# A change to a kernel

A Trainium2 kernel in raw Bass. Each change is traced through the code before it is run; then its result is given, and at the end why.

## The inputs

From the reference program:

~~~python
kernel_name = 'mk_gnn_ffn_d1_gnn_r8_0d0028'
~~~

The reference program's inputs, by name, type and shape:

~~~text
x: float32 [1250, 512]
src: int32 [20000]
dst: int32 [20000]
L0_gnn_W_l: float32 [512, 512]
L0_gnn_b_l: float32 [512]
L0_gnn_W_r: float32 [512, 512]
L0_gnn_gamma: float32 [512]
L0_gnn_beta: float32 [512]
L0_ffn_gate_w: float32 [4, 512]
L0_ffn_gate_b: float32 [4]
L0_ffn_ln1_w: float32 [4, 512]
L0_ffn_ln1_b: float32 [4, 512]
L0_ffn_in_proj_w: float32 [4, 1536, 512]
L0_ffn_in_proj_b: float32 [4, 1536]
L0_ffn_out_proj_w: float32 [4, 512, 512]
L0_ffn_out_proj_b: float32 [4, 512]
L0_ffn_ln2_w: float32 [4, 512]
L0_ffn_ln2_b: float32 [4, 512]
L0_ffn_mlp_w1: float32 [4, 256, 512]
L0_ffn_mlp_b1: float32 [4, 256]
L0_ffn_mlp_w2: float32 [4, 512, 256]
L0_ffn_mlp_b2: float32 [4, 512]
~~~

## The kernel

This version passes the check below. Parts that the changes do not touch are left out, as marked.

~~~python
from contextlib import ExitStack
import concourse.bass as bass
from concourse import mybir
F32 = mybir.dt.float32
F16 = mybir.dt.float16
I32 = mybir.dt.int32
ALU = mybir.AluOpType
ACT = mybir.ActivationFunctionType
AX = mybir.AxisListType
N = 1250
D = 512
P = 128
TT = 125
NT = N // TT
NB = 5
BW = N // NB
# ... lines 17 to 26 stand in the diff
LW = NB * LB
DS = D + 5
# ... lines 29 to 32 left out
HD = D // H
# ... lines 34 to 49 left out
FAR = -30000.0
# ... lines 51 to 67 left out
    first = nx // 6 if nx > 4 else nx // 4
# ... lines 69 to 78 left out
def program(nc, x, src, dst, gnn_w, gnn_par, gate_w, gate_b, ew, epar_d, erow, out):
    stack = ExitStack()
    with stack:
        def sem(name):
            return stack.enter_context(nc.semaphore(name))
        def sb(name, shape, dt, where=None):
            return (where or stack).enter_context(nc.sbuf_tensor(name, shape, dt))
# ... lines 86 to 89 left out
        ident = sb("ident", [P, P], F32)
        nblocks = sb("nblocks", [1, NE], I32)
        slots = sb("slots", [TT, NT, 2], I32)
        first_n = sb("first_n", [P, NE], F32)
# ... lines 94 to 130 stand in the diff
        half = sb("half", [P, NT], F32, gnn)
        rstd = sb("rstd", [P, NT], F32, gnn)
        bn6 = sb("bn6", [P, KC, NB, 6], F32, gnn)
        bnmv = sb("bnmv", [P, KC, 2], F32, gnn)
# ... lines 135 to 143 stand in the diff
        ident_h = sb("ident_h", [P, P], F16)
        q_hi = sb("q_hi", [P, 2, LW], F16)
        k_hi = sb("k_hi", [P, 2, LW], F16)
# ... lines 147 to 167 left out
        before = sb("before", [TT, 2, NE, NT], F32, route)
# ... lines 169 to 212 left out
        pp, sbk, stb, pvb = banks[0:2], banks[2:4], banks[4:6], banks[6:8]
        s_x = [sem(f"s_xin{t}") for t in range(NT)]
        s_edges = sem("s_edges")
        s_gw = sem("s_gw")
# ... lines 217 to 250 stand in the diff
        s_hT = sem("s_hT")
        s_bn = sem("s_bn")
        s_bnr = sem("s_bnr")
# ... lines 254 to 260 stand in the diff
        s_routed = sem("s_routed")
        s_epar = sem("s_epar")
        s_ep = sem("s_ep")
        s_pair = sem("s_pair")
        s_idle = sem("s_idle")
# ... lines 266 to 271 left out
        s_nr = [sem(f"s_nr{b}") for b in range(NB)]
# ... lines 273 to 322 left out
        s_rpch = sem("s_rpch")
        s_logit = sem("s_logit")
# ... lines 325 to 333 stand in the diff
        def _(sp):
            def load_piece(e, p):
                if isinstance(e, int):
                    if p >= WB:
                        sp.wait_ge(s_elo, p - WB + 1)
                    rows_of_e = ew[e:e + 1, :, :]
                else:
                    rows_of_e = ew[bass.ds(nc.s_assert_within(e, 0, NE - 1), 1), :, :]
# ... lines 342 to 357 stand in the diff
            sp.dma_start(gate[:, :], gate_w.partition_broadcast(TT)).then_inc(s_gate, 16)
            sp.dma_start(gate_bias[:, :], gate_b.partition_broadcast(TT)).then_inc(s_gate, 16)
            for p in range(QKV_P):
                load_piece(0, p)
            sp.wait_ge(s_marks, 1)
            sp.dma_start(marks_dram, marks[:, :, :, :]).then_inc(s_marksout, 16)
            sp.wait_ge(s_x2out, 16 * NT)
            sp.wait_ge(s_marksout, 16)
            sp.wait_ge(s_scat, 16 * (2 * NT + 2 * NE))
            sp.sem_inc(s_routed, 1)
            sp.dma_start(epar[:, :, :], epar_d).then_inc(s_epar, 16)
            sp.wait_ge(s_nblocks, 1)
            sp.wait_ge(s_econst, 9)
# ... lines 371 to 392 left out
            with sp.Fori(0, NE) as e:
                sp.wait_ge(s_fin, e + 1)
# ... lines 395 to 399 left out
        def _(pool):
            def low_weights(e, p):
                cols = slice(p * WP, (p + 1) * WP)
                pool.wait_ge(s_ehi, e * NWP + (p + 1))
                nc.gpsimd.tensor_tensor(w16[:, 1, cols], w_stage[:, p % WB, :], w16[:, 0, cols],
# ... lines 405 to 452 stand in the diff
            nc.gpsimd.memset(minus_half[:, :], -0.5).then_inc(s_rpch, 1)
            nc.gpsimd.memset(tri[:, :], 1.0).then_inc(s_rpch, 1)
            nc.gpsimd.memset(ones_r[:, :], 1.0).then_inc(s_tri, 1)
            nc.gpsimd.iota(list0[:, :, :], pattern=[[LIST, NE], [0, NT]], base=0, channel_multiplier=0,
                           allow_small_or_imprecise_dtypes=True).then_inc(s_tri, 1)
            nc.gpsimd.iota(pad_iota[:, :, :], pattern=[[LIST, NE], [P, 2]], base=0, channel_multiplier=1,
                           allow_small_or_imprecise_dtypes=True).then_inc(s_tri, 1)
            nc.gpsimd.iota(pos[:, :], pattern=[[1, LW]], base=0, channel_multiplier=0,
                           allow_small_or_imprecise_dtypes=True).then_inc(s_tri, 1)
            pool.wait_ge(s_rpch, 2)
            nc.gpsimd.affine_select(out=tri[:, :], in_=tri[:, :], compare_op=ALU.is_gt, fill=0.0,
                                    base=0, pattern=[[1, TT]], channel_multiplier=-1).then_inc(s_tri, 1)
            pool.wait_ge(s_rmv, 1)
            nc.gpsimd.tensor_tensor(rrstd[:, :], rmv[:, :, 1], minus_half[:, :], ALU.pow).then_inc(s_rr, 1)
            nc.gpsimd.memset(zeros[:, :], 0.0).then_inc(s_zero, 1)
            nc.gpsimd.iota(rows[:, :, D + 4], pattern=[[TT, NT]], base=-int(NOT_A_ROW), channel_multiplier=1,
                           allow_small_or_imprecise_dtypes=True).then_inc(s_rr, 1)
# ... lines 470 to 508 left out
            def expert_pool(e, nb):
# ... lines 510 to 571 left out
                pool.sem_inc(s_given, 1)
                for r in (taken, normed, summed, added, gathered):
                    r.settle()
            with nc.gpsimd.Fori(0, NE) as e:
                nb_e = nc.gpsimd.value_load(nblocks[0:1, bass.ds(e, 1)], min_val=1, max_val=NB)
                for nb in range(1, NB + 1):
                    with nc.gpsimd.If(nb_e == nb):
                        expert_pool(e, nb)
        @block.scalar
        def _(act):
# ... lines 582 to 633 stand in the diff
                                     scale=scale[:, c:c + 1]).then_inc(s_relu, 1)
# ... lines 635 to 641 left out
            act.sem_inc(s_taken, 2)
            act.sem_inc(s_exp, 2)
            filled = Tally(act, "act_filled", 0)
            split = Tally(act, "act_split", 2)
            divided = Tally(act, "act_divided", 1)
            act.sem_inc(s_on, 2)
# ... lines 648 to 660 left out
            def expert_act(e, nb):
# ... lines 662 to 740 left out
                for k in range(2 * ns):
                    hc, s = k // ns, k % ns
                    cn = spans[s][1]
                    act.wait_ge(s_pp, filled.at(k + 1))
                    act.wait_ge(s_split, split.at(k - 1))
                    nc.scalar.activation(t32[:, k % 2, 0:cn], pp[k % 2][:, 0:cn], ACT.Gelu,
                                         bias=ep[:, B1 + hc:B1 + hc + 1]).then_inc(s_taken, 1)
# ... lines 748 to 752 left out
            with nc.scalar.Fori(0, NE) as e:
                nb_e = nc.scalar.value_load(nblocks[0:1, bass.ds(e, 1)], min_val=1, max_val=NB)
                for nb in range(1, NB + 1):
                    with nc.scalar.If(nb_e == nb):
                        expert_act(e, nb)
# ... lines 758 to 846 stand in the diff
                if t >= 2:
                    pe.wait_ge(s_x2, t - 1)
# ... lines 849 to 855 left out
            nc.tensor.matmul(banks[0][0:TT, 0:2 * NE * NT], tri[:, :], members, start=True, stop=True).then_inc(s_pref, 1)
            nc.tensor.matmul(banks[1][:, 0:2 * NE * NT], ones_r[:, :], members, start=True, stop=True).then_inc(s_tot, 1)
# ... lines 858 to 865 left out
            split = Tally(pe, "pe_split", 2)
# ... lines 867 to 1043 left out
        def _(dve):
            chain = [0]
            def link(ins):
# ... lines 1047 to 1137 stand in the diff
            link(last)
            nc.vector.tensor_scalar(bnmv[:, :, 1], bnmv[:, :, 1], EPS, None, ALU.add).then_inc(s_bn, 1)
            dve.wait_ge(s_bnr, 1)
            link(nc.vector.tensor_tensor(scale[:, :], bnr[:, :], par[:, 1, :], ALU.mult))
            link(nc.vector.tensor_tensor(shift[:, :], bnmv[:, :, 0], scale[:, :], ALU.mult))
# ... lines 1143 to 1152 stand in the diff
                    last = nc.vector.bn_stats(rst6[:, t, :], src_rows(t)).then_inc(s_rst, 1)
# ... lines 1154 to 1157 left out
                nc.vector.tensor_scalar(rmv[:, :, 1], rmv[:, :, 1], EPS, None, ALU.add).then_inc(s_rmv, 1)
                dve.wait_ge(s_rr, stage * 2 + 1)
            dve.wait_ge(s_x2, NT)
            row_stats(lambda t: x2[:, t, :], 0)
            for t in range(NT):
                nc.vector.tensor_scalar(rows[:, t, 0:D], x2[:, t, :], rmv[:, t, 0:1], rrstd[:, t:t + 1],
                                        ALU.subtract, ALU.mult).then_inc(s_xf, 1)
# ... lines 1165 to 1488 left out
def kernel(**inputs):
# ... lines 1490 to 1495 left out
    def by_chunk(w):
        w = w.transpose(0, 2, 1)
        return w.reshape(NE, -1, P, w.shape[2]).transpose(0, 2, 1, 3).reshape(NE, P, -1)
# ... lines 1499 to 1506 stand in the diff
        'gate_w': a['L0_ffn_gate_w'],
        'gate_b': a['L0_ffn_gate_b'].reshape(1, NE),
# ... lines 1509 to 1525 left out
~~~

## The check

Each version is built for the chip and then run in the instruction-level simulator with its race detector on. The run must end, and the outputs must be finite and agree with the reference within bounds. A version can fail by a data race, a semaphore race, a deadlock, NaN or inf, wrong values, a read of memory that it has not written, or a refusal by the build. The simulator fills memory that was never written with NaN and refuses most reads of bytes that still belong to an earlier tile.

## Change 1, to the kernel above

~~~diff
--- before.py
+++ after.py
@@ -17,10 +17,14 @@
 KC = D // P
 E_EDGES = 20000
 NCH = E_EDGES // TT
-G = 8
+G = 2
 NG = NCH // G
-GS = 5
-GH = G // 2
+NEST = 16
+RING = 4
+NA = N + 2
+ROWS16 = 112
+Y_EARLY = 5
+Y_BESIDE = ((5, 6, 7), (8, 9))
 EPS = 1e-5
 NE = 4
 LB = 256
@@ -94,37 +98,36 @@
         x2_mem = sb("x2_mem", [P, NTL * DS], F32)
         x2 = x2_mem[0:TT, 0:NT * D].rearrange("p (t d) -> p t d", t=NT)
         w_raw = x2_mem[:, 0:2 * KC * D]
+        x2_rows = x2_mem[0:TT, 0:NT * D]
         banks = [stack.enter_context(nc.psum_tensor(f"bank{i}", [P, 512], F32)) for i in range(8)]
         gnn = ExitStack()
         big = sb("big", [P, NT * D], F32, gnn)
         xn = big[0:TT, :].rearrange("p (t d) -> p t d", t=NT)
         h_gnn = big[:, 0:KC * N].rearrange("p (c n) -> p c n", c=KC)
-        xn_hi = sb("xn_hi", [TT, NT, D], F16, gnn)
-        xn_lo = sb("xn_lo", [TT, NT, D], F16, gnn)
         xnT_hi = sb("xnT_hi", [P, KC, N], F16, gnn)
         xnT_lo = sb("xnT_lo", [P, KC, N], F16, gnn)
+        y_hi = sb("y_hi", [TT, NT, D], F16, gnn)
+        y_lo = sb("y_lo", [TT, NT, D], F16, gnn)
         at_hi = sb("at_hi", [TT, NT, N], F16, gnn)
         at_lo = sb("at_lo", [TT, NT, N], F16, gnn)
-        onehot = sb("onehot", [P, 2 * KC * N], F16, gnn)
-        oh_src = onehot[0:TT, :].rearrange("p (v g n) -> p v g n", v=2, g=GH)
-        agg = onehot[:, :].rearrange("p (h c n) -> p h c n", h=2, c=KC)
-        oh_dst = sb("oh_dst", [TT, 2, GH, TT], F16, gnn)
+        oh_src = sb("oh_src", [TT, RING, G, NA], F16, gnn)
+        oh_dst = sb("oh_dst", [TT, RING, G, TT], F16, gnn)
         iota = sb("iota", [TT, N], F16, gnn)
-        edge_i = sb("edge_i", [TT, 2, NCH], I32, gnn)
-        edge = sb("edge", [TT, 2, NCH], F32, gnn)
-        a_row = sb("a_row", [TT, 2, N], F32, gnn)
-        a_turn = sb("a_turn", [TT, 2, 4 * TT], F32, gnn)
+        edge_i = sb("edge_i", [TT, 2, G, NG], I32, gnn)
+        edge = sb("edge", [TT, 2, G, 2 * NG], F32, gnn)
+        a_row = sb("a_row", [TT, NA], F32, gnn)
+        a_turn = sb("a_turn", [TT, 3, 4 * TT], F32, gnn)
         w_hi = sb("w_hi", [P, 2, KC, D], F16, gnn)
         w_lo = sb("w_lo", [P, 2, KC, D], F16, gnn)
         par = sb("par", [P, 3, KC], F32, gnn)
-        span = sb("span", [P, 2, NG], F32, gnn)
-        span_all = sb("span_all", [P, 2, NG], F32, gnn)
-        tile0 = sb("tile0", [1, NT, NG], F32, gnn)
-        meet_f = sb("meet_f", [1, 2, NT, NG], F32, gnn)
+        reach = sb("reach", [NG, 2], F32, gnn)
+        tile_lo = sb("tile_lo", [NG, NT], F32, gnn)
+        g_up = sb("g_up", [NG, 1], F32, gnn)
+        g_down = sb("g_down", [NG, 1], F32, gnn)
+        meet_f = sb("meet_f", [NG, 2, NT], F32, gnn)
+        meet_v = sb("meet_v", [NG, 2, NT], F32, gnn)
+        meet_c = sb("meet_c", [2 * NT, 1], F32, gnn)
         meets = sb("meets", [1, 2, NT], I32, gnn)
-        edge_to = sb("edge_to", [1, 2, NT], F32, gnn)
-        g1 = sb("g1", [1, NG], F32, gnn)
-        ones_h = sb("ones_h", [TT, P], F16, gnn)
         zrow = sb("zrow", [1, 640], F16, gnn)
         st6 = sb("st6", [P, NT, 6], F32, gnn)
         mv = sb("mv", [P, NT, 2], F32, gnn)
@@ -135,9 +138,8 @@
         bnr = sb("bnr", [P, KC], F32, gnn)
         scale = sb("scale", [P, KC], F32, gnn)
         shift = sb("shift", [P, KC], F32, gnn)
-        rc = sb("rc", [P, 2, BW], F32, gnn)
-        agg_f = sb("agg_f", [P, 2, BW], F32, gnn)
-        x_again = sb("x_again", [TT, 2, D], F32, gnn)
+        rc = sb("rc", [TT, 2], F32, gnn)
+        minus_one = sb("minus_one", [TT, 1], F32, gnn)
         gnn.close()
         w_stage = sb("w_stage", [P, WB, WP], F32)
         w16 = sb("w16", [P, 2, WCOLS], F16)
@@ -217,34 +219,38 @@
         s_par = sem("s_par")
         s_id = sem("s_id")
         s_const = sem("s_const")
+        s_ones = sem("s_ones")
         s_mv = sem("s_mv")
         s_rstd = sem("s_rstd")
         s_xn = sem("s_xn")
-        s_xhi = sem("s_xhi")
-        s_xlo = sem("s_xlo")
         s_whi = sem("s_whi")
         s_wlo = sem("s_wlo")
         s_xt = sem("s_xt")
         s_xthi = sem("s_xthi")
         s_xtlo = sem("s_xtlo")
-        s_span = sem("s_span")
-        s_span_all = sem("s_span_all")
+        s_y1 = sem("s_y1")
+        s_yhi = sem("s_yhi")
+        s_ylo = sem("s_ylo")
+        s_edge = sem("s_edge")
+        s_edgeT = sem("s_edgeT")
+        s_reach = sem("s_reach")
+        s_meetv = sem("s_meetv")
+        s_meetT = sem("s_meetT")
+        s_meetc = sem("s_meetc")
+        s_meetR = sem("s_meetR")
         s_meets = sem("s_meets")
         s_dch = sem("s_dch")
-        s_oh = [sem(f"s_oh{v}") for v in range(2)]
-        s_ohused = [sem(f"s_ohused{v}") for v in range(2)]
+        s_oh = sem("s_oh")
+        s_ohused = sem("s_ohused")
         s_arow = sem("s_arow")
         s_acopy = sem("s_acopy")
+        s_rc0 = sem("s_rc0")
+        s_rc1 = sem("s_rc1")
+        s_gw1 = sem("s_gw1")
+        s_ascale = sem("s_ascale")
         s_at = sem("s_at")
         s_athi = sem("s_athi")
         s_atlo = sem("s_atlo")
-        s_cnt = sem("s_cnt")
-        s_rc = sem("s_rc")
-        s_sum = sem("s_sum")
-        s_aggf = sem("s_aggf")
-        s_agghi = sem("s_agghi")
-        s_agglo = sem("s_agglo")
-        s_rc0 = sem("s_rc0")
         s_st = sem("s_st")
         s_bn6 = sem("s_bn6")
         s_h = sem("s_h")
@@ -254,7 +260,7 @@
         s_scale = sem("s_scale")
         s_relu = sem("s_relu")
         s_back = sem("s_back")
-        s_xagain = [sem(f"s_xagain{i}") for i in range(2)]
+        s_xagain = sem("s_xagain")
         s_x2 = sem("s_x2")
         s_x2out = sem("s_x2out")
         s_pch = sem("s_pch")
@@ -325,9 +331,10 @@
         w_r = w_raw.rearrange("p (m c n) -> p m c n", m=2, c=KC)
         x_t = x.rearrange("(t p) d -> p t d", p=TT)
         out_t = out.rearrange("(t p) d -> p t d", p=TT)
-        b_at = [banks[6], banks[7]]
-        ab = [banks[0:3], banks[3:6]]
-        A_COLS = [(0, 512), (512, 512), (1024, N - 1024)]
+        b_t = [banks[6], banks[7]]
+        b_h = [banks[3], banks[4]]
+        ab = banks[0:3]
+        A_COLS = [(0, 512), (512, 512), (1024, N + 1 - 1024)]
         AT_COLS = [(0, 4), (4, 4), (8, 2)]
         block = stack.enter_context(nc.Block())
         @block.sync
@@ -342,16 +349,15 @@
                     sp.wait_ge(s_elo, e * NWP + (p - WB + 1))
                 sp.dma_start(w_stage[:, p % WB, :], rows_of_e[:, :, p * WP:(p + 1) * WP].rearrange(
                     "a p n -> (a p) n")).then_inc(s_wst[p % WB], 16)
-            sp.dma_start(edge_i[:, 0, :], src).then_inc(s_edges, 16)
-            sp.dma_start(edge_i[:, 1, :], dst).then_inc(s_edges, 16)
+            sp.dma_start(edge_i[:, 1, :, :], dst.rearrange("p (i g) -> p i g", i=G)).then_inc(s_edges, 16)
+            sp.dma_start(edge_i[:, 0, :, :], src.rearrange("p (i g) -> p i g", i=G)).then_inc(s_edges, 16)
             for t in range(NT):
-                sp.dma_start(xn[:, t, :], x_t[:, t, :]).then_inc(s_x[t], 16)
-            sp.dma_start(w_raw, gnn_w).then_inc(s_gw, 16)
+                for r in (slice(0, ROWS16), slice(ROWS16, TT)):
+                    sp.dma_start(xn[r, t, :], x_t[r, t, :]).then_inc(s_x[t], 16)
             sp.dma_start(par[:, :, :], gnn_par).then_inc(s_par, 16)
-            for t in range(NT):
-                if t >= 2:
-                    sp.wait_ge(s_x2, t - 1)
-                sp.dma_start(x_again[:, t % 2, :], x_t[:, t, :]).then_inc(s_xagain[t % 2], 16)
+            sp.wait_ge(s_wlo, 2)
+            for r in (slice(0, ROWS16), slice(ROWS16, TT)):
+                sp.dma_start(x2[r, :, :], x_t[r, :, :]).then_inc(s_xagain, 16)
             for t in range(NT):
                 sp.wait_ge(s_x2, t + 1)
                 sp.dma_start(out_t[:, t, :], x2[:, t, :]).then_inc(s_x2out, 16)
@@ -405,48 +411,48 @@
                                         ALU.subtract).then_inc(s_elo, 1)
             nc.gpsimd.memset(ident[:, :], 0.0).then_inc(s_pch, 1)
             nc.gpsimd.memset(half[:, :], -0.5).then_inc(s_pch, 1)
-            nc.gpsimd.memset(ones_h[:, :], 1.0).then_inc(s_const, 1)
-            nc.gpsimd.memset(zrow[:, :], 0.0).then_inc(s_const, 1)
-            nc.gpsimd.iota(iota[:, :], pattern=[[1, N]], base=0, channel_multiplier=0,
+            nc.gpsimd.iota(tile_lo[:, :], pattern=[[TT, NT]], base=0, channel_multiplier=0,
                            allow_small_or_imprecise_dtypes=True).then_inc(s_const, 1)
-            nc.gpsimd.iota(tile0[:, :, :], pattern=[[TT, NT], [0, NG]], base=0, channel_multiplier=0,
+            nc.gpsimd.iota(g_up[:, :], pattern=[[0, 1]], base=1, channel_multiplier=1,
                            allow_small_or_imprecise_dtypes=True).then_inc(s_const, 1)
-            nc.gpsimd.iota(g1[:, :], pattern=[[1, NG]], base=1, channel_multiplier=0,
+            nc.gpsimd.iota(g_down[:, :], pattern=[[0, 1]], base=NG, channel_multiplier=-1,
                            allow_small_or_imprecise_dtypes=True).then_inc(s_const, 1)
             pool.wait_ge(s_pch, 2)
             nc.gpsimd.affine_select(out=ident[:, :], in_=ident[:, :], compare_op=ALU.not_equal, fill=1.0,
                                     base=0, pattern=[[-1, P]], channel_multiplier=1).then_inc(s_id, 1)
-            pool.wait_ge(s_span, 1)
-            for k in range(2):
-                nc.gpsimd.partition_all_reduce(span_all[:, k, :], span[:, k, :], P,
-                                               bass.bass_isa.ReduceOp.max).then_inc(s_span_all, 1)
-            pool.wait_ge(s_mv, 1)
-            nc.gpsimd.tensor_tensor(rstd[0:TT, :], mv[0:TT, :, 1], half[0:TT, :], ALU.pow).then_inc(s_rstd, 1)
-            for t in range(NT):
-                pool.wait_ge(s_xhi, t + 1)
-                nc.gpsimd.tensor_tensor(xn_lo[:, t, :], xn[:, t, :], xn_hi[:, t, :], ALU.subtract).then_inc(s_xlo, 1)
+            nc.gpsimd.iota(iota[:, :], pattern=[[1, N]], base=0, channel_multiplier=0,
+                           allow_small_or_imprecise_dtypes=True).then_inc(s_const, 1)
+            nc.gpsimd.memset(zrow[:, :], 0.0).then_inc(s_const, 1)
+            nc.gpsimd.memset(oh_src[:, :, :, N:NA], 1.0).then_inc(s_ones, 1)
+            nc.gpsimd.memset(minus_one[:, :], -1.0).then_inc(s_rc1, 1)
+            for half_t in range(2):
+                tiles = slice(half_t * NB, (half_t + 1) * NB)
+                pool.wait_ge(s_mv, half_t + 1)
+                nc.gpsimd.tensor_tensor(rstd[0:TT, tiles], mv[0:TT, tiles, 1], half[0:TT, tiles],
+                                        ALU.pow).then_inc(s_rstd, 1)
             for m in range(2):
                 pool.wait_ge(s_whi, m + 1)
                 nc.gpsimd.tensor_tensor(w_lo[:, m, :, :], w_r[:, m, :, :], w_hi[:, m, :, :],
                                         ALU.subtract).then_inc(s_wlo, 1)
             pool.sem_inc(s_atlo, 2)
-            with nc.gpsimd.Fori(0, NT // 2) as tt:
-                for u in range(2):
-                    t = tt * 2 + u
-                    for k, (s0, sn) in enumerate(AT_COLS):
-                        pool.wait_ge(s_athi, t * 3 + (k + 3))
-                        pool.sem_inc(s_idle, 1)
-                        nc.gpsimd.tensor_tensor(at_lo[:, s0:s0 + sn, bass.ds(t * TT, TT)],
-                                                a_turn[:, (3 * u + k) % 2, 0:sn * TT].rearrange(
-                                                    "p (s n) -> p s n", s=sn),
-                                                at_hi[:, s0:s0 + sn, bass.ds(t * TT, TT)],
-                                                ALU.subtract).then_inc(s_atlo, 1)
-            pool.sem_inc(s_agglo, 2)
-            with nc.gpsimd.Fori(0, NB) as b:
-                for c in range(KC):
-                    pool.wait_ge(s_agghi, b * KC + (c + 1))
-                    nc.gpsimd.tensor_tensor(agg[:, 1, c, bass.ds(b * BW, BW)], agg_f[:, c % 2, :],
-                                            agg[:, 0, c, bass.ds(b * BW, BW)], ALU.subtract).then_inc(s_agglo, 1)
+            pool.wait_ge(s_rc1, 1)
+            with nc.gpsimd.Fori(0, NT) as t:
+                pool.wait_ge(s_acopy, t + 1)
+                pool.sem_inc(s_idle, 1)
+                nc.gpsimd.tensor_scalar(rc[:, 0:1], a_row[:, N:N + 1], 1.0, None, ALU.max).then_inc(s_rc0, 1)
+                pool.wait_ge(s_rc0, t + 1)
+                pool.sem_inc(s_idle, 1)
+                nc.gpsimd.tensor_tensor(rc[:, 1:2], rc[:, 0:1], minus_one[:, :], ALU.pow).then_inc(s_rc1, 1)
+                pool.wait_ge(s_rc1, t + 2)
+                pool.sem_inc(s_idle, 1)
+                nc.gpsimd.tensor_scalar(a_row[:, 0:N], a_row[:, 0:N], rc[:, 1:2], None, ALU.mult).then_inc(s_ascale, 1)
+                for k, (s0, sn) in enumerate(AT_COLS):
+                    pool.wait_ge(s_athi, t * 3 + (k + 1))
+                    pool.sem_inc(s_idle, 1)
+                    nc.gpsimd.tensor_tensor(at_lo[:, s0:s0 + sn, bass.ds(t * TT, TT)],
+                                            a_turn[:, k, 0:sn * TT].rearrange("p (s n) -> p s n", s=sn),
+                                            at_hi[:, s0:s0 + sn, bass.ds(t * TT, TT)],
+                                            ALU.subtract).then_inc(s_atlo, 1)
             pool.wait_ge(s_bn, 1)
             nc.gpsimd.tensor_tensor(bnr[:, :], bnmv[:, :, 1], half[:, 0:KC], ALU.pow).then_inc(s_bnr, 1)
             pool.wait_ge(s_x2, NT)
@@ -582,52 +588,56 @@
             def high_weights(e, p):
                 act.wait_ge(s_wst[p % WB], e * (16 * NWP // WB) + 16 * (p // WB + 1))
                 nc.scalar.copy(w16[:, 0, p * WP:(p + 1) * WP], w_stage[:, p % WB, :]).then_inc(s_ehi, 1)
-            act.sem_inc(s_acopy, 2)
-            act.sem_inc(s_athi, 2)
             act.sem_inc(s_hT, 2)
-            for t in range(NT):
-                act.wait_ge(s_xn, t + 1)
-                nc.scalar.copy(xn_hi[:, t, :], xn[:, t, :]).then_inc(s_xhi, 1)
-            for t in range(NT):
+            act.dma_start(w_r[:, 0, :, :].rearrange("p c n -> p (c n)"), gnn_w[:, 0:KC * D]).then_inc(s_gw, 16)
+            act.dma_start(w_r[:, 1, :, :].rearrange("p c n -> p (c n)"), gnn_w[:, KC * D:2 * KC * D]).then_inc(s_gw1, 16)
+            def high_x(t):
                 act.wait_ge(s_xt, t + 1)
                 nc.scalar.copy(xnT_hi[:, :, t * TT:(t + 1) * TT],
-                               banks[6 + t % 2][:, 0:KC * TT].rearrange("p (c n) -> p c n", c=KC)).then_inc(s_xthi, 1)
-            act.wait_ge(s_gw, 16)
-            for m in range(2):
-                nc.scalar.copy(w_hi[:, m, :, :], w_r[:, m, :, :]).then_inc(s_whi, 1)
-            def copy_rows(t, u):
+                               b_t[t % 2][:, 0:KC * TT].rearrange("p (c n) -> p c n", c=KC)).then_inc(s_xthi, 1)
+            def high_y(t):
+                act.wait_ge(s_y1, t + 1)
+                nc.scalar.copy(y_hi[:, t, :], b_h[t % 2][0:TT, :]).then_inc(s_yhi, 1)
+            def copy_rows(t):
                 act.wait_ge(s_arow, t + 1)
                 for k, (c0, cn) in enumerate(A_COLS):
-                    last = nc.scalar.copy(a_row[:, u, c0:c0 + cn], ab[u][k][0:TT, 0:cn])
+                    last = nc.scalar.copy(a_row[:, c0:c0 + cn], ab[k][0:TT, 0:cn])
                 last.then_inc(s_acopy, 1)
-            def high_counts(t, u):
+            def high_counts(t):
                 for k, (s0, sn) in enumerate(AT_COLS):
-                    r = (3 * u + k) % 2
-                    transposed, split = t * 3 + (k + 1), t * 3 + (k + 1)
+                    transposed, split = t * 3 + (k + 1), t * 3 + k
                     act.wait_ge(s_at, transposed)
                     act.wait_ge(s_atlo, split)
-                    nc.scalar.copy(a_turn[:, r, 0:sn * TT], b_at[r][0:TT, 0:sn * TT])
+                    nc.scalar.copy(a_turn[:, k, 0:sn * TT], b_t[k % 2][0:TT, 0:sn * TT])
                     nc.scalar.copy(at_hi[:, s0:s0 + sn, bass.ds(t * TT, TT)],
-                                   b_at[r][0:TT, 0:sn * TT].rearrange("p (s n) -> p s n", s=sn)
+                                   b_t[k % 2][0:TT, 0:sn * TT].rearrange("p (s n) -> p s n", s=sn)
                                    ).then_inc(s_athi, 1)
-            copy_rows(0, 0)
-            with nc.scalar.Fori(0, NT // 2 - 1) as tt:
+            def features(b, cs):
+                for c in cs:
+                    act.wait_ge(s_h, b * KC + (c + 1))
+                    nc.scalar.activation(h_gnn[:, c, bass.ds(b * BW, BW)], b_h[c % 2][:, 0:BW], ACT.Identity,
+                                         bias=par[:, 0, c:c + 1]).then_inc(s_hT, 1)
+            act.wait_ge(s_gw, 16)
+            nc.scalar.copy(w_hi[:, 0, :, :], w_r[:, 0, :, :]).then_inc(s_whi, 1)
+            for t in range(NT):
+                high_x(t)
+                if 1 <= t <= Y_EARLY:
+                    high_y(t - 1)
+                if t == 5:
+                    act.wait_ge(s_gw1, 16)
+                    nc.scalar.copy(w_hi[:, 1, :, :], w_r[:, 1, :, :]).then_inc(s_whi, 1)
+            for t, ys in enumerate(Y_BESIDE):
+                copy_rows(t)
+                for k in ys:
+                    high_y(k)
+                high_counts(t)
+            act.wait_ge(s_par, 16)
+            with nc.scalar.Fori(1, NB) as b:
                 for u in range(2):
-                    copy_rows(tt * 2 + u + 1, 1 - u)
-                    high_counts(tt * 2 + u, u)
-            copy_rows(NT - 1, 1)
-            high_counts(NT - 2, 0)
-            high_counts(NT - 1, 1)
-            with nc.scalar.Fori(0, NB) as b:
-                for c in range(KC):
-                    act.wait_ge(s_aggf, b * KC + (c + 3))
-                    nc.scalar.copy(agg[:, 0, c, bass.ds(b * BW, BW)], agg_f[:, c % 2, :]).then_inc(s_agghi, 1)
-            act.wait_ge(s_par, 16)
-            with nc.scalar.Fori(0, NB) as b:
-                for c in range(KC):
-                    act.wait_ge(s_h, b * KC + (c + 1))
-                    nc.scalar.activation(h_gnn[:, c, bass.ds(b * BW, BW)], banks[c % 2][:, 0:BW], ACT.Identity,
-                                         bias=par[:, 0, c:c + 1]).then_inc(s_hT, 1)
+                    copy_rows(b * 2 + u)
+                    features(b - 1, (2 * u, 2 * u + 1))
+                    high_counts(b * 2 + u)
+            features(NB - 1, range(KC))
             act.wait_ge(s_scale, 1)
             for c in range(KC):
                 nc.scalar.activation(h_gnn[:, c, :], h_gnn[:, c, :], ACT.Relu, bias=shift[:, c:c + 1],
@@ -758,89 +768,105 @@
         @block.tensor
         def _(pe):
             pe.wait_ge(s_id, 1)
-            for t in range(NT):
+            pe.wait_ge(s_edge, 1)
+            for i in range(G):
+                last = nc.tensor.transpose(banks[0][0:NG, i * TT:(i + 1) * TT], edge[:, 1, i, 0:NG], ident[0:TT, 0:TT])
+            last.then_inc(s_edgeT, 1)
+            pe.wait_ge(s_meetv, 1)
+            nc.tensor.transpose(banks[1][0:2 * NT, 0:NG], meet_v[:, :, :].rearrange("p k t -> p (k t)"),
+                                ident[0:NG, 0:NG]).then_inc(s_meetT, 1)
+            pe.wait_ge(s_meetc, 1)
+            nc.tensor.transpose(banks[2][0:1, 0:2 * NT], meet_c[:, :], ident[0:2 * NT, 0:2 * NT]).then_inc(s_meetR, 1)
+            def turn_x(t):
                 pe.wait_ge(s_xn, t + 1)
                 if t >= 2:
                     pe.wait_ge(s_xtlo, t - 1)
                 for c in range(KC):
-                    last = nc.tensor.transpose(banks[6 + t % 2][:, c * TT:(c + 1) * TT],
+                    last = nc.tensor.transpose(b_t[t % 2][:, c * TT:(c + 1) * TT],
                                                xn[:, t, c * P:(c + 1) * P], ident[0:TT, 0:TT])
                 last.then_inc(s_xt, 1)
+            def project_y(t):
+                pe.wait_ge(s_xtlo, t + 1)
+                if t >= 2:
+                    pe.wait_ge(s_ylo, t - 1)
+                mine = slice(t * TT, (t + 1) * TT)
+                for k, (a, w) in enumerate([(xnT_hi, w_hi), (xnT_lo, w_hi), (xnT_hi, w_lo)]):
+                    for j in range(KC):
+                        last = nc.tensor.matmul(b_h[t % 2][0:TT, :], a[:, j, mine], w[:, 0, j, :],
+                                                start=(k == 0 and j == 0), stop=(k == 2 and j == KC - 1))
+                last.then_inc(s_y1, 1)
+            for t in range(NT):
+                turn_x(t)
+                if t == 1:
+                    pe.wait_ge(s_wlo, 1)
+                if 1 <= t <= Y_EARLY:
+                    project_y(t - 1)
             pe.wait_ge(s_const, 5)
-            pe.wait_ge(s_meets, 1)
+            pe.wait_ge(s_ones, 1)
+            pe.wait_ge(s_meets, 2)
             filled = pe.alloc_register("pe_filled")
             pe.reg_mov(filled, 1)
-            def count_rows(t, u):
-                pe.wait_ge(s_acopy, t + 1)
+            def count_rows(t):
+                first = nc.tensor.value_load(meets[0:1, 0, bass.ds(t, 1)], min_val=0, max_val=NG)
+                end = nc.tensor.value_load(meets[0:1, 1, bass.ds(t, 1)], min_val=0, max_val=NG)
+                if not isinstance(t, int) or t >= 1:
+                    pe.wait_ge(s_acopy, t)
                 for k, (c0, cn) in enumerate(A_COLS):
-                    nc.tensor.matmul(ab[u][k][0:TT, 0:cn], zrow[0:1, 0:TT], zrow[0:1, 0:cn], start=True, stop=True,
+                    nc.tensor.matmul(ab[k][0:TT, 0:cn], zrow[0:1, 0:TT], zrow[0:1, 0:cn], start=True, stop=True,
                                      skip_group_check=True)
-                first = nc.tensor.value_load(meets[0:1, 0, bass.ds(t, 1)], min_val=0, max_val=2 * NG)
-                end = nc.tensor.value_load(meets[0:1, 1, bass.ds(t, 1)], min_val=0, max_val=NG)
-                with nc.tensor.Fori(0, NG // GS) as gs:
-                    with nc.tensor.If((gs * GS + GS > first) & (gs * GS < end)):
-                        for gi in range(GS):
-                            g = gs * GS + gi
-                            with nc.tensor.If((g >= first) & (g < end)):
-                                fill = nc.tensor.snap(filled)
-                                for v in range(2):
-                                    pe.wait_ge(s_oh[v], fill)
-                                    for i in range(GH):
-                                        for k, (c0, cn) in enumerate(A_COLS):
-                                            last = nc.tensor.matmul(ab[u][k][0:TT, 0:cn], oh_dst[:, v, i, :],
-                                                                    oh_src[:, v, i, c0:c0 + cn], start=False,
-                                                                    stop=True, skip_group_check=True)
-                                    last.then_inc(s_ohused[v], 1)
-                                pe.reg_add(filled, filled, 1)
-                nc.tensor.matmul(ab[u][0][0:TT, 0:1], zrow[0:1, 0:TT], zrow[0:1, 0:1], start=False, stop=True,
+                def group(block, j):
+                    with nc.tensor.If(first + (block * NEST + j) < end):
+                        fill = nc.tensor.snap(filled)
+                        slot = fill % RING
+                        pe.wait_ge(s_oh, fill)
+                        for i in range(G):
+                            for k, (c0, cn) in enumerate(A_COLS):
+                                last = nc.tensor.matmul(ab[k][0:TT, 0:cn], oh_dst[:, bass.ds(slot, 1), i, :],
+                                                        oh_src[:, bass.ds(slot, 1), i, c0:c0 + cn], start=False,
+                                                        stop=True, skip_group_check=True)
+                        last.then_inc(s_ohused, 1)
+                        pe.reg_add(filled, filled, 1)
+                        if j + 1 < NEST:
+                            group(block, j + 1)
+                with nc.tensor.Fori(0, NG // NEST) as block:
+                    group(block, 0)
+                nc.tensor.matmul(ab[0][0:TT, 0:1], zrow[0:1, 0:TT], zrow[0:1, 0:1], start=False, stop=True,
                                  skip_group_check=True).then_inc(s_arow, 1)
-            def turn_rows(t, u):
-                pe.wait_ge(s_acopy, t + 3)
+            def turn_rows(t):
+                pe.wait_ge(s_ascale, t + 1)
                 for k, (s0, sn) in enumerate(AT_COLS):
-                    pe.wait_ge(s_athi, t * 3 + (k + 1))
+                    pe.wait_ge(s_athi, t * 3 + k)
                     for s in range(sn):
-                        last = nc.tensor.transpose(b_at[(3 * u + k) % 2][0:TT, s * TT:(s + 1) * TT],
-                                                   a_row[:, u, (s0 + s) * TT:(s0 + s + 1) * TT], ident[0:TT, 0:TT])
+                        last = nc.tensor.transpose(b_t[k % 2][0:TT, s * TT:(s + 1) * TT],
+                                                   a_row[:, (s0 + s) * TT:(s0 + s + 1) * TT], ident[0:TT, 0:TT])
                     last.then_inc(s_at, 1)
-            pe.wait_ge(s_xtlo, NT)
-            count_rows(0, 0)
-            with nc.tensor.Fori(0, NT // 2 - 1) as tt:
+            def combine(b, cs):
+                pe.wait_ge(s_atlo, b * 6 + 8)
+                for c in cs:
+                    pe.wait_ge(s_hT, b * KC + (c + 1))
+                    feats = slice(c * P, (c + 1) * P)
+                    for k, (w, a) in enumerate([(w_hi, xnT_hi), (w_lo, xnT_hi), (w_hi, xnT_lo)]):
+                        for j in range(KC):
+                            nc.tensor.matmul(b_h[c % 2][:, 0:BW], w[:, 1, j, feats], a[:, j, bass.ds(b * BW, BW)],
+                                             start=(k == 0 and j == 0), stop=False)
+                    for k, (w, a) in enumerate([(y_hi, at_hi), (y_lo, at_hi), (y_hi, at_lo)]):
+                        for j in range(NT):
+                            last = nc.tensor.matmul(b_h[c % 2][:, 0:BW], w[:, j, feats], a[:, j, bass.ds(b * BW, BW)],
+                                                    start=False, stop=(k == 2 and j == NT - 1))
+                    last.then_inc(s_h, 1)
+            for t, ys in enumerate(Y_BESIDE):
+                count_rows(t)
+                for k in ys:
+                    project_y(k)
+                turn_rows(t)
+            pe.wait_ge(s_wlo, 2)
+            pe.wait_ge(s_ylo, NT)
+            with nc.tensor.Fori(1, NB) as b:
                 for u in range(2):
-                    count_rows(tt * 2 + u + 1, 1 - u)
-                    turn_rows(tt * 2 + u, u)
-            count_rows(NT - 1, 1)
-            turn_rows(NT - 2, 0)
-            turn_rows(NT - 1, 1)
-            pe.wait_ge(s_xlo, NT)
-            pe.wait_ge(s_atlo, 3 * NT + 2)
-            with nc.tensor.Fori(0, NB) as b:
-                pe.wait_ge(s_rc, b + 1)
-                for k, m in enumerate([at_hi, at_lo]):
-                    for s in range(NT):
-                        last = nc.tensor.matmul(banks[2][:, 0:BW], ones_h[:, :], m[:, s, bass.ds(b * BW, BW)],
-                                                start=(k == 0 and s == 0), stop=(k == 1 and s == NT - 1))
-                last.then_inc(s_cnt, 1)
-                for c in range(KC):
-                    pe.wait_ge(s_aggf, b * KC + (c + 1))
-                    for k, (w, m) in enumerate([(xn_hi, at_hi), (xn_lo, at_hi), (xn_hi, at_lo)]):
-                        for s in range(NT):
-                            last = nc.tensor.matmul(banks[c % 2][:, 0:BW], w[:, s, c * P:(c + 1) * P],
-                                                    m[:, s, bass.ds(b * BW, BW)],
-                                                    start=(k == 0 and s == 0), stop=(k == 2 and s == NT - 1))
-                    last.then_inc(s_sum, 1)
-            pe.wait_ge(s_wlo, 2)
-            pe.wait_ge(s_agglo, NB * KC + 2)
-            with nc.tensor.Fori(0, NB) as b:
-                for c in range(KC):
-                    pe.wait_ge(s_hT, b * KC + (c + 1))
-                    for m, (hi, lo) in enumerate([(agg[:, 0], agg[:, 1]), (xnT_hi, xnT_lo)]):
-                        for k, (w, a) in enumerate([(w_hi, hi), (w_lo, hi), (w_hi, lo)]):
-                            for j in range(KC):
-                                last = nc.tensor.matmul(banks[c % 2][:, 0:BW], w[:, m, j, c * P:(c + 1) * P],
-                                                        a[:, j, bass.ds(b * BW, BW)],
-                                                        start=(m == 0 and k == 0 and j == 0),
-                                                        stop=(m == 1 and k == 2 and j == KC - 1))
-                    last.then_inc(s_h, 1)
+                    count_rows(b * 2 + u)
+                    combine(b - 1, (2 * u, 2 * u + 1))
+                    turn_rows(b * 2 + u)
+            combine(NB - 1, range(KC))
             for t in range(NT):
                 if t == 0:
                     pe.wait_ge(s_relu, KC)
@@ -1047,91 +1073,100 @@
                 chain[0] += 1
                 ins.then_inc(s_dch, 1)
                 dve.wait_ge(s_dch, chain[0])
-            dve.sem_inc(s_aggf, 2)
-            dve.sem_inc(s_rc, 1)
-            link(nc.vector.memset(span[:, :, :], FAR))
             dve.wait_ge(s_edges, 32)
-            link(nc.vector.tensor_copy(edge[:, :, :], edge_i[:, :, :]))
-            by_group = edge[:, 1, :].rearrange("p (g i) -> p g i", g=NG)
-            nc.vector.tensor_reduce(span[0:TT, 0, :], by_group, AX.X, ALU.max)
-            link(nc.vector.tensor_reduce(span[0:TT, 1, :], by_group, AX.X, ALU.min, negate=True))
-            dve.sem_inc(s_span, 1)
-            for t in range(NT):
-                dve.wait_ge(s_x[t], 16)
-                nc.vector.bn_stats(st6[0:TT, t, :], xn[:, t, :]).then_inc(s_st, 1)
-            for t in range(NT):
-                dve.wait_ge(s_st, t + 1)
-                last = nc.vector.bn_aggr(mv[0:TT, t, :], st6[0:TT, t, :])
-            link(last)
-            nc.vector.tensor_scalar(mv[0:TT, :, 1], mv[0:TT, :, 1], EPS, None, ALU.add).then_inc(s_mv, 1)
-            dve.wait_ge(s_span_all, 2)
-            dve.wait_ge(s_const, 5)
-            hi_all = span_all[0:1, 0, :].unsqueeze(1).broadcast_to([1, NT, NG])
-            lo_all = span_all[0:1, 1, :].unsqueeze(1).broadcast_to([1, NT, NG])
-            nc.vector.tensor_tensor(meet_f[:, 0], hi_all, tile0[:, :, :], ALU.is_ge)
-            link(nc.vector.tensor_tensor(meet_f[:, 1], lo_all, tile0[:, :, :], ALU.add))
-            link(nc.vector.tensor_scalar(meet_f[:, 1], meet_f[:, 1], float(-(TT - 1)), None, ALU.is_ge))
-            link(nc.vector.tensor_tensor(meet_f[:, 0], meet_f[:, 0], meet_f[:, 1], ALU.mult))
-            g_next = g1[0:1, :].unsqueeze(1).broadcast_to([1, NT, NG])
-            link(nc.vector.scalar_tensor_tensor(meet_f[:, 1], g_next, float(-(NG + 1)), meet_f[:, 0],
-                                                ALU.add, ALU.mult))
-            nc.vector.tensor_reduce(edge_to[:, 0, :], meet_f[:, 1], AX.X, ALU.min)
-            link(nc.vector.tensor_tensor(meet_f[:, 0], meet_f[:, 0], g_next, ALU.mult))
-            link(nc.vector.tensor_reduce(edge_to[:, 1, :], meet_f[:, 0], AX.X, ALU.max))
-            link(nc.vector.tensor_scalar(edge_to[:, 0, :], edge_to[:, 0, :], float(NG), None, ALU.add))
-            nc.vector.tensor_copy(meets[:, :, :], edge_to[:, :, :]).then_inc(s_meets, 1)
-            dve.wait_ge(s_rstd, 1)
-            for t in range(NT):
-                nc.vector.tensor_scalar(xn[:, t, :], xn[:, t, :], mv[0:TT, t, 0:1], rstd[0:TT, t:t + 1],
-                                        ALU.subtract, ALU.mult).then_inc(s_xn, 1)
-            for t in range(NT):
+            nc.vector.tensor_copy(edge[:, :, :, 0:NG], edge_i[:, :, :, :]).then_inc(s_edge, 1)
+            dve.wait_ge(s_edgeT, 1)
+            seen = banks[0][0:NG, 0:G * TT]
+            nc.vector.tensor_reduce(reach[:, 0:1], seen, AX.X, ALU.max).then_inc(s_reach, 1)
+            nc.vector.tensor_reduce(reach[:, 1:2], seen, AX.X, ALU.min).then_inc(s_reach, 1)
+            dve.wait_ge(s_const, 3)
+            dve.wait_ge(s_reach, 2)
+            nc.vector.tensor_scalar(meet_f[:, 0, :], tile_lo[:, :], reach[:, 0:1], None, ALU.is_le)
+            link(nc.vector.tensor_scalar(meet_f[:, 1, :], tile_lo[:, :], float(TT - 1), reach[:, 1:2], ALU.add,
+                                         ALU.is_ge))
+            nc.vector.scalar_tensor_tensor(meet_v[:, 0, :], meet_f[:, 0, :], g_down[:, 0:1], meet_f[:, 1, :],
+                                           ALU.mult, ALU.mult)
+            link(nc.vector.scalar_tensor_tensor(meet_v[:, 1, :], meet_f[:, 0, :], g_up[:, 0:1], meet_f[:, 1, :],
+                                                ALU.mult, ALU.mult))
+            dve.sem_inc(s_meetv, 1)
+            def row_moments(half_t):
+                tiles = slice(half_t * NB, (half_t + 1) * NB)
+                for t in range(half_t * NB, (half_t + 1) * NB):
+                    dve.wait_ge(s_x[t], 32)
+                    nc.vector.bn_stats(st6[0:TT, t, :], xn[:, t, :]).then_inc(s_st, 1)
+                for t in range(half_t * NB, (half_t + 1) * NB):
+                    dve.wait_ge(s_st, t + 1)
+                    last = nc.vector.bn_aggr(mv[0:TT, t, :], st6[0:TT, t, :])
+                link(last)
+                nc.vector.tensor_scalar(mv[0:TT, tiles, 1], mv[0:TT, tiles, 1], EPS, None, ALU.add).then_inc(s_mv, 1)
+            def normalise(half_t):
+                dve.wait_ge(s_rstd, half_t + 1)
+                for t in range(half_t * NB, (half_t + 1) * NB):
+                    nc.vector.tensor_scalar(xn[:, t, :], xn[:, t, :], mv[0:TT, t, 0:1], rstd[0:TT, t:t + 1],
+                                            ALU.subtract, ALU.mult).then_inc(s_xn, 1)
+            row_moments(0)
+            dve.wait_ge(s_meetT, 1)
+            nc.vector.tensor_reduce(meet_c[:, :], banks[1][0:2 * NT, 0:NG], AX.X, ALU.max).then_inc(s_meetc, 1)
+            normalise(0)
+            dve.wait_ge(s_meetR, 1)
+            nc.vector.tensor_scalar(meets[:, 0, :], banks[2][0:1, 0:NT], -1.0, float(NG), ALU.mult,
+                                    ALU.add).then_inc(s_meets, 1)
+            nc.vector.tensor_copy(meets[:, 1, :], banks[2][0:1, NT:2 * NT]).then_inc(s_meets, 1)
+            row_moments(1)
+            normalise(1)
+            def low_x(t):
                 dve.wait_ge(s_xthi, t + 1)
                 cols = slice(t * TT, (t + 1) * TT)
                 nc.vector.tensor_tensor(xnT_lo[:, :, cols],
-                                        banks[6 + t % 2][:, 0:KC * TT].rearrange("p (c n) -> p c n", c=KC),
+                                        b_t[t % 2][:, 0:KC * TT].rearrange("p (c n) -> p c n", c=KC),
                                         xnT_hi[:, :, cols], ALU.subtract).then_inc(s_xtlo, 1)
-            dve.wait_ge(s_meets, 1)
-            for v in range(2):
-                dve.sem_inc(s_ohused[v], 1)
+            def low_y(t):
+                dve.wait_ge(s_yhi, t + 1)
+                nc.vector.tensor_tensor(y_lo[:, t, :], b_h[t % 2][0:TT, :], y_hi[:, t, :],
+                                        ALU.subtract).then_inc(s_ylo, 1)
+            for t in range(NT):
+                low_x(t)
+                if 1 <= t <= Y_EARLY:
+                    low_y(t - 1)
+            dve.sem_inc(s_ohused, RING)
+            dve.wait_ge(s_meets, 2)
+            dve.wait_ge(s_const, 5)
             filled = dve.alloc_register("dve_filled")
             dve.reg_mov(filled, 1)
             def one_hots(t):
-                first = nc.vector.value_load(meets[0:1, 0, bass.ds(t, 1)], min_val=0, max_val=2 * NG)
+                first = nc.vector.value_load(meets[0:1, 0, bass.ds(t, 1)], min_val=0, max_val=NG)
                 end = nc.vector.value_load(meets[0:1, 1, bass.ds(t, 1)], min_val=0, max_val=NG)
-                with nc.vector.Fori(0, NG // GS) as gs:
-                    with nc.vector.If((gs * GS + GS > first) & (gs * GS < end)):
-                        for gi in range(GS):
-                            g = gs * GS + gi
-                            with nc.vector.If((g >= first) & (g < end)):
-                                fill = nc.vector.snap(filled)
-                                for v in range(2):
-                                    dve.wait_ge(s_ohused[v], fill)
-                                    for i in range(GH):
-                                        c = g * G + (v * GH + i)
-                                        nc.vector.tensor_scalar(oh_src[:, v, i, :], iota[:, :],
-                                                                edge[:, 0, bass.ds(c, 1)], None, ALU.is_equal)
-                                        last = nc.vector.tensor_scalar(oh_dst[:, v, i, :],
-                                                                       iota[:, bass.ds(t * TT, TT)],
-                                                                       edge[:, 1, bass.ds(c, 1)], None, ALU.is_equal)
-                                    last.then_inc(s_oh[v], 1)
-                                dve.reg_add(filled, filled, 1)
-            with nc.vector.Fori(0, NT) as t:
-                one_hots(t)
-            with nc.vector.Fori(0, NB) as b:
-                dve.wait_ge(s_cnt, b + 1)
-                nc.vector.tensor_scalar(rc[:, 0, :], banks[2][:, 0:BW], 1.0, None, ALU.max).then_inc(s_rc0, 1)
-                dve.wait_ge(s_rc0, b + 1)
-                nc.vector.reciprocal(rc[:, 1, :], rc[:, 0, :]).then_inc(s_rc, 1)
-                dve.wait_ge(s_rc, b + 2)
-                for c in range(KC):
-                    dve.wait_ge(s_sum, b * KC + (c + 1))
-                    dve.wait_ge(s_agglo, b * KC + (c + 1))
-                    nc.vector.tensor_tensor(agg_f[:, c % 2, :], banks[c % 2][:, 0:BW], rc[:, 1, :],
-                                            ALU.mult).then_inc(s_aggf, 1)
-            with nc.vector.Fori(0, NB) as b:
+                def group(block, j):
+                    g = first + (block * NEST + j)
+                    with nc.vector.If(g < end):
+                        fill = nc.vector.snap(filled)
+                        slot = fill % RING
+                        dve.wait_ge(s_ohused, fill)
+                        for i in range(G):
+                            nc.vector.tensor_scalar(oh_src[:, bass.ds(slot, 1), i, 0:N].rearrange("p a n -> p (a n)"),
+                                                    iota[:, :], edge[:, 0, i, bass.ds(g, 1)], None, ALU.is_equal)
+                            last = nc.vector.tensor_scalar(oh_dst[:, bass.ds(slot, 1), i, :].rearrange("p a n -> p (a n)"),
+                                                           iota[:, bass.ds(t * TT, TT)],
+                                                           edge[:, 1, i, bass.ds(g, 1)], None, ALU.is_equal)
+                        last.then_inc(s_oh, 1)
+                        dve.reg_add(filled, filled, 1)
+                        if j + 1 < NEST:
+                            group(block, j + 1)
+                with nc.vector.Fori(0, NG // NEST) as block:
+                    group(block, 0)
+            def column_moments(b):
                 for c in range(KC):
                     dve.wait_ge(s_hT, b * KC + (c + 3))
                     nc.vector.bn_stats(bn6[:, c, bass.ds(b, 1), :], h_gnn[:, c, bass.ds(b * BW, BW)]).then_inc(s_bn6, 1)
+            for t, ys in enumerate(Y_BESIDE):
+                one_hots(t)
+                for k in ys:
+                    low_y(k)
+            with nc.vector.Fori(1, NB) as b:
+                one_hots(b * 2)
+                one_hots(b * 2 + 1)
+                column_moments(b - 1)
+            column_moments(NB - 1)
             dve.wait_ge(s_bn6, NB * KC)
             for c in range(KC):
                 last = nc.vector.bn_aggr(bnmv[:, c, :], bn6[:, c, :, :].rearrange("p b s -> p (b s)"))
@@ -1143,10 +1178,9 @@
             nc.vector.tensor_tensor(shift[:, :], par[:, 2, :], shift[:, :], ALU.subtract).then_inc(s_scale, 1)
             for t in range(NT):
                 dve.wait_ge(s_back, t + 1)
-                dve.wait_ge(s_xagain[t % 2], 16 * (t // 2 + 1))
                 if t == 0:
-                    dve.wait_ge(s_wlo, 2)
-                nc.vector.tensor_tensor(x2[:, t, :], banks[2 + t % 2][0:TT, :], x_again[:, t % 2, :],
+                    dve.wait_ge(s_xagain, 32)
+                nc.vector.tensor_tensor(x2[:, t, :], banks[2 + t % 2][0:TT, :], x2[:, t, :],
                                         ALU.add).then_inc(s_x2, 1)
             def row_stats(src_rows, stage):
                 for t in range(NT):
@@ -1499,8 +1533,8 @@
     a = {k: _np.asarray(v) for k, v in inputs.items()}
     lay = {
         'x': a['x'],
-        'src': a['src'].reshape(NCH, TT).T,
-        'dst': a['dst'].reshape(NCH, TT).T,
+        'src': a['src'].reshape(NG, G, TT).transpose(2, 1, 0).reshape(TT, NCH),
+        'dst': a['dst'].reshape(NG, G, TT).transpose(2, 1, 0).reshape(TT, NCH),
         'gnn_w': _np.concatenate([a[k].T.reshape(KC, P, D).transpose(1, 0, 2).reshape(P, KC * D)
                                   for k in ('L0_gnn_W_l', 'L0_gnn_W_r')], 1),
         'gnn_par': _np.stack([chunked(a[k]) for k in ('L0_gnn_b_l', 'L0_gnn_gamma', 'L0_gnn_beta')], 1),
~~~

### Trace

1. Hunks in order.
- Constants: G=2, so NG=160//2=80. NEST=16, RING=4, NA=1252.
- SBUF: xn_hi/xn_lo become y_hi/y_lo. oh_src and oh_dst become 4-slot rings. edge gets 2*NG columns, a_row becomes single, a_turn gets three slots, meet_v and meet_c are new, x_again goes.
- Semaphores: about 14 come and 13 go.
- Banks: b_t=6,7; b_h=3,4; ab=0..2.
- SP: edges, x in two row parts, x reloaded into x2 after s_wlo.
- Pool: new constants, then a per-tile count, reciprocal and scale loop.
- ACT, PE, DVE: project y = xn·W_l first, then interleave count, turn and combine.
- Host: edges laid out (i g).

2. Space. Bytes per partition: onehot 20000 to oh_src 4*2*1252*2=20032; oh_dst 2000 to 2000; edge 1280 to 2560; a_row 10000 to 5008; a_turn 4000 to 6000. rc and agg_f (4000) and x_again (4096) nearly vanish. The gnn region shrinks, so space is no question.

3. Edge layout. `reshape(NG, G, TT).transpose(2, 1, 0)` gives [TT, G, NG] flattened, matching "p (i g)". Group g holds chunks 2g and 2g+1. Each `edge[:, 1, i, 0:NG]` [125,80] transposes to bank 0 [80,125] at i*125, and the reductions over 250 columns give the group max and min.

4. Meets. The flags are tile_lo<=max and tile_lo+124>=min. g_down=80-g, so its max is 80-gmin, and `-1.0 ... float(NG)` yields gmin. g_up's max is the last index plus one. No hit gives 80 and 0, so nothing runs. reach is fenced by s_reach 2, meet_f by link, meet_v by link before `sem_inc(s_meetv, 1)`. tile_lo, g_up and g_down are the first three s_const increments. Banks 0 to 2 are read by DVE before s_meets 2, which PE awaits before zeroing them.

5. Does edge go out of bounds or get read unwritten? g=first+block*16+j is at most 80+64+15=159, inside 160 columns. It is used only under g<end<=80, where the copy wrote. DVE reads its own edge after s_edgeT, which follows s_edge through PE.

6. Do PE and DVE nests agree? Both test first+block*16+j<end; five blocks of 16 cover 80. A false test skips the deeper ones, all false too. Both bump `filled` once per group.

7. Ring. s_ohused begins at 4. Fills 1..4 use slots 1,2,3,0 freely; fill 5 takes slot 1 and waits for 5, reached once PE consumes fill 1. Column N is set by the memset with s_ones, which PE awaits; DVE writes only 0:N. ab[2] takes columns 1024..1250, 227 wide, including the ones column.

8. Projection. For t=0..9 PE turns x(t); for t=1..5 it projects y(t-1) after xtlo>=t. wlo>=1 needs whi 1, from ACT after s_gw. y(2) into bank 3 needs ylo 1, so low_y(0) has read it. ACT interleaves high_x(t), high_y(t-1); DVE low_x(t), low_y(t-1): no cycle. At t=5 ACT awaits gw1, a DMA it already issued.

9. Suspicion: turn_rows(0) writes bank 6, last read by low_x(8), while project_y(7) only awaits xtlo 8. But turn_rows(0) follows count_rows(0), whose `pe.wait_ge(s_oh, fill)` is met by one-hots issued after low_x(9) on the FIFO Vector queue. That orders banks 6 and 7 as long as tile 0 has edges; with 20000 edges over 1250 nodes it does. ACT's reads precede s_xthi, which low_x awaits.

10. a_row across tiles. ACT copy_rows(t) waits s_arow t+1, signalled by a PE matmul after turn_rows(t-1), which waited s_ascale t. MATMULs complete in program order, so old readers are finished. Pool's count read precedes ascale. count_rows(t) waits s_acopy t, so the three banks are evacuated.

11. Pool self-dependencies. rc[:,0] then s_rc0 t+1; pow, then s_rc1 t+2 (the memset gave 1); then scale. Every read is fenced. Column N holds the in-degree, max with 1, power -1: the same mean. No Pool operand is in PSUM.

12. Turn slots. high_counts waits s_atlo>=3t+k with 2 preloaded, so 3t+k-2 real completions, exactly slot k of t-1. For t=1,k=0 that is 1. PE at k waits s_athi 3t+k; k=2 reuses bank 6 after two copies. The preload of s_athi is gone and Pool's wait is now 3t+k+1, consistent.

13. Combine. combine(0) wants atlo 8: six pieces plus 2, tiles 0 and 1. combine(4) wants 32: all thirty plus 2. hT starts at 2; c=2 wants 3, so c=0's bank is read. s_ylo NT closes low_y on banks 3 and 4. The order W_r·xn plus y·A/count equals W_l·mean plus W_r·x by linearity. Split products keep three of the four terms; A/count in hi and lo loses little.

14. Loop b=1 interleave. DVE does one_hots(2), (3), then column_moments(0), wanting hT up to 6, supplied by features(0,(2,3)). PE does count(2), combine(0,0..1), turn(2), count(3), combine(0,2..3), turn(3). ACT mirrors it. The one-hots for tile 3 precede the moments, so there is no cycle. h_gnn overlays xn, whose transposes were over earlier.

15. x2. w_raw sits in x2_mem. SP reloads after s_wlo 2, which follows both Pool reads and, through s_whi, ACT's. DVE waits s_xagain 32 and adds in place. s_x[t] wait is 32 for two DMAs. Row parts 0:112 and 112:125 cover all rows.

16. Operands. Matmul takes [TT,1,cn] views through `bass.ds(slot, 1)` against 2-D outputs, with a slot expression and sixteen nested Ifs each snapping a register. The Trainium skill does not say how many registers exist; this is the leftover build risk. Semaphores rise by about one; the full total is not printed.

17. Weighing. The riskiest new access is the first turn into bank 6 after low_x(8), closed by `pe.wait_ge(s_oh, fill)`. No fault found; nested registers and an order resting on data remain. The forecast is a pass.

Verdict before the run: it passes the check (chance of passing: 77 in 100).

### Result

The version passed the check. It also gave the right result on a Trainium2 chip.

## Why change 1 passed

A near version deadlocked:

~~~text
DeadlockException: Deadlock detected!
simulate(): machine quiescent with 11 timeline(s) still parked — deadlock:
  The program has branches, so an instruction said to be still to come may never run.
  Core 0: PE is stuck at I-8140 (RegisterMove, just before kernel.py:808): s_meets (Sem134) is 0 and must be >= 1. Nothing found on this core adds to it.
  Core 0: SP is stuck at I-79 (DMACopy, kernel.py:363): s_x2 (Sem157) is 0 and must be >= 1. DVE I-27815 (TensorTensor, kernel.py:1179) would add 1, but comes 737 instructions after I-36915, where DVE is stuck; 9 more instructions would add to it.
[cut]
~~~

From that version to this one:

~~~diff
--- before.py
+++ after.py
@@ -442,6 +442,8 @@
                 nc.gpsimd.tensor_scalar(rc[:, 0:1], a_row[:, N:N + 1], 1.0, None, ALU.max).then_inc(s_rc0, 1)
                 pool.wait_ge(s_rc0, t + 1)
+                pool.sem_inc(s_idle, 1)
                 nc.gpsimd.tensor_tensor(rc[:, 1:2], rc[:, 0:1], minus_one[:, :], ALU.pow).then_inc(s_rc1, 1)
                 pool.wait_ge(s_rc1, t + 2)
+                pool.sem_inc(s_idle, 1)
                 nc.gpsimd.tensor_scalar(a_row[:, 0:N], a_row[:, 0:N], rc[:, 1:2], None, ALU.mult).then_inc(s_ascale, 1)
                 for k, (s0, sn) in enumerate(AT_COLS):
@@ -802,5 +804,5 @@
             pe.wait_ge(s_const, 5)
             pe.wait_ge(s_ones, 1)
-            pe.wait_ge(s_meets, 1)
+            pe.wait_ge(s_meets, 2)
             filled = pe.alloc_register("pe_filled")
             pe.reg_mov(filled, 1)
@@ -1108,6 +1110,7 @@
             normalise(0)
             dve.wait_ge(s_meetR, 1)
-            nc.vector.tensor_scalar(meets[:, 0, :], banks[2][0:1, 0:NT], -1.0, float(NG), ALU.mult, ALU.add)
-            nc.vector.tensor_copy(meets[:, 1, :], banks[2][0:1, NT:2 * NT])
+            nc.vector.tensor_scalar(meets[:, 0, :], banks[2][0:1, 0:NT], -1.0, float(NG), ALU.mult,
+                                    ALU.add).then_inc(s_meets, 1)
+            nc.vector.tensor_copy(meets[:, 1, :], banks[2][0:1, NT:2 * NT]).then_inc(s_meets, 1)
             row_moments(1)
             normalise(1)
@@ -1127,4 +1130,5 @@
                     low_y(t - 1)
             dve.sem_inc(s_ohused, RING)
+            dve.wait_ge(s_meets, 2)
             dve.wait_ge(s_const, 5)
             filled = dve.alloc_register("dve_filled")
~~~

The easiest break is the hand-over of the group bounds. `meets` is written by two Vector instructions and then read by `value_load` on both PE and DVE. In this version `tensor_scalar` writes row 0 and `tensor_copy` writes row 1, each with `.then_inc(s_meets, 1)`. PE waits `pe.wait_ge(s_meets, 2)` and DVE waits `dve.wait_ge(s_meets, 2)` before any bound is loaded. Two increments meet two waits for 2, so both rows have landed.

The near version wrote the same two rows but neither write incremented the semaphore, while PE waited for 1. Its message fits exactly: PE is stuck because "s_meets (Sem134) is 0 and must be >= 1. Nothing found on this core adds to it". The SP wait on `s_x2` follows from DVE being parked earlier. Likely DVE was starved of ring slots, since only PE raises `s_ohused` after the preload of 4; the cut message does not show its wait.

The near version's DVE also had no wait on `s_meets` before loading `meets`; its waits in between were on other semaphores. What that alone would do is not run. The deciding rule, from code and message, is that a wait needs increments reaching its value. The PSUM page adds that increments belong on the producing engine instruction.

The trace in hindsight. The forecast was right. Step 4 came nearest: it used `s_meets` 2 to order the bank reads before PE's zeroing, but never checked DVE's own wait before its `value_load`.

Step 9 is false: "project_y(7) only awaits xtlo 8". It also waits `s_ylo` 6, given by low_y(5), which DVE issues after low_x(9) and one_hots(0). That closes banks 6 and 7 before turn_rows(0) even with tile 0 empty, so "as long as tile 0 has edges" is false too, as is step 17's "an order resting on data".

Step 16's doubt about registers had no printed limit behind it; the result settles that the build accepts them.

To carry over. When a change hands computed loop bounds to several engines, count the increments on the instructions that write them, and check that every reader, the writing engine's own `value_load` included, waits for the full count or for a signal that follows the completion of those writes.
